# A change to a kernel

A Trainium2 kernel in Tile. Each change is traced through the code before it is run; then its result is given, and at the end why.

## The inputs

From the reference program:

~~~python
kernel_name = 'mk_cond_seq_d1_seqx_r2_8a3083'
~~~

The reference program's inputs, by name, type and shape:

~~~text
x: float32 [2, 2048, 512]
cond_1024: float32 [2, 512]
L0_cond_g1: float32 [512]
L0_cond_g2: float32 [512]
L0_cond_w_qkv: float32 [512, 1536]
L0_cond_b_qkv: float32 [1536]
L0_cond_w_ao: float32 [512, 512]
L0_cond_b_ao: float32 [512]
L0_cond_w_fc: float32 [512, 4096]
L0_cond_b_fc: float32 [4096]
L0_cond_w_fo: float32 [2048, 512]
L0_cond_b_fo: float32 [512]
L0_cond_w_t1: float32 [512, 1024]
L0_cond_b_t1: float32 [1024]
L0_cond_w_t2: float32 [512, 2048]
L0_cond_b_t2: float32 [2048]
~~~

## The kernel

This version passes the check below.

~~~python
import math
from contextlib import ExitStack
import numpy as np
import concourse.bass as bass
import concourse.tile as tile
from concourse import mybir
from concourse.masks import make_identity
from concourse._compat import with_exitstack
F32 = mybir.dt.float32
AF = mybir.ActivationFunctionType
ALU = mybir.AluOpType
AX = mybir.AxisListType
PSUM = bass.MemoryType.PSUM
P = 128
B, T, D, H = 2, 2048, 512, 16
HD = D // H
DFF = 4 * D
EPS = float(np.finfo(np.float32).eps)
KC = D // P
TB = 512
NB = T // TB
NT = TB // P
NKT = T // P
NG = D // P
NF = DFF // P
C_BQK = 0
C_G1 = C_BQK + 2 * KC
C_G2 = C_G1 + KC
C_BT1 = C_G2 + KC
C_BT2 = C_BT1 + 2 * KC
C_BFC = C_BT2 + 4 * KC
C_COND = C_BFC + 2 * NF
NCOL = C_COND + B * KC
@with_exitstack
def tile_cond_block(
    ctx: ExitStack,
    tc: tile.TileContext,
    x: bass.AP,
    cols: bass.AP,
    rows: bass.AP,
    w_qkv: bass.AP,
    w_ao: bass.AP,
    w_fc: bass.AP,
    w_fo: bass.AP,
    w_t1: bass.AP,
    w_t2: bass.AP,
    cos_t: bass.AP,
    sin_t: bass.AP,
    rot: bass.AP,
    out: bass.AP,
):
    nc = tc.nc
    mm = nc.tensor.matmul
    const = ctx.enter_context(tc.tile_pool(name="const", bufs=1))
    xpool = ctx.enter_context(tc.tile_pool(name="xpool", bufs=NB))
    stat = ctx.enter_context(tc.tile_pool(name="stat", bufs=2))
    cv = const.tile([P, NCOL], F32, name="cv")
    nc.sync.dma_start(out=cv, in_=cols)
    ident = const.tile([P, P], F32, name="ident")
    make_identity(nc, ident)
    ones = const.tile([P, P], F32, name="ones")
    nc.vector.memset(ones, 1.0)
    epsc = const.tile([P, 1], F32, name="epsc")
    nc.vector.memset(epsc, EPS)
    mpad = []
    for i in range(2):
        m = const.tile([P, P], F32, name=f"mpad{i}")
        nc.vector.memset(m, 0.0)
        mpad.append(m)
    def load_x(b):
        tiles = []
        for j in range(NB):
            xt = xpool.tile([P, NT, D], F32, tag="x", name=f"x_{b}_{j}")
            nc.sync.dma_start(
                out=xt,
                in_=x[b, j * TB : (j + 1) * TB, :].rearrange("(t p) d -> p t d", p=P),
            )
            tiles.append(xt)
        return tiles
    gain = const.tile([P, 2, B, KC], F32, name="gain")
    shift = const.tile([P, 2, B, KC], F32, name="shift")
    with tc.tile_pool(name="tw", bufs=1) as tw, tc.tile_pool(
        name="tps", bufs=1, space=PSUM
    ) as tps:
        wt1 = tw.tile([P, KC, 2 * D], F32, name="wt1")
        nc.sync.dma_start(out=wt1, in_=w_t1.rearrange("(k p) n -> p k n", p=P))
        wt2 = []
        for i in range(4):
            w = tw.tile([P, KC, D], F32, name=f"wt2_{i}")
            nc.sync.dma_start(
                out=w,
                in_=w_t2[:, i * D : (i + 1) * D].rearrange("(k p) n -> p k n", p=P),
            )
            wt2.append(w)
        x_b = load_x(0)
        cond = cv[:, C_COND : C_COND + B * KC].rearrange("p (k b) -> p k b", b=B)
        ps1 = tps.tile([P, 2 * KC, B], F32, name="ps1")
        for n in range(2 * KC):
            for k in range(KC):
                mm(
                    ps1[:, n, :],
                    wt1[:, k, n * P : (n + 1) * P],
                    cond[:, k, :],
                    start=(k == 0),
                    stop=(k == KC - 1),
                )
        t1 = tw.tile([P, 2 * KC, B], F32, name="t1")
        nc.vector.tensor_tensor(
            t1,
            ps1,
            cv[:, C_BT1 : C_BT1 + 2 * KC].unsqueeze(2).to_broadcast([P, 2 * KC, B]),
            ALU.add,
        )
        sg1 = tw.tile([P, KC, B], F32, name="sg1")
        nc.scalar.activation(sg1, t1[:, KC:, :], AF.Sigmoid)
        nc.vector.tensor_tensor(sg1, sg1, t1[:, KC:, :], ALU.mult)
        nc.vector.tensor_tensor(sg1, sg1, t1[:, :KC, :], ALU.mult)
        ps2 = tps.tile([P, 4 * KC, B], F32, name="ps2")
        for n in range(4 * KC):
            for k in range(KC):
                mm(
                    ps2[:, n, :],
                    wt2[n // KC][:, k, (n % KC) * P : (n % KC + 1) * P],
                    sg1[:, k, :],
                    start=(k == 0),
                    stop=(k == KC - 1),
                )
        t2 = tw.tile([P, 4 * KC, B], F32, name="t2")
        nc.vector.tensor_tensor(
            t2,
            ps2,
            cv[:, C_BT2 : C_BT2 + 4 * KC].unsqueeze(2).to_broadcast([P, 4 * KC, B]),
            ALU.add,
        )
        for n in range(2):
            g = cv[:, C_G1 + n * KC : C_G1 + (n + 1) * KC]
            for b in range(B):
                nc.vector.tensor_copy(
                    shift[:, n, b, :], t2[:, 2 * n * KC : (2 * n + 1) * KC, b]
                )
                nc.vector.scalar_tensor_tensor(
                    gain[:, n, b, :],
                    t2[:, (2 * n + 1) * KC : (2 * n + 2) * KC, b],
                    1.0,
                    g,
                    ALU.add,
                    ALU.mult,
                )
    wao = const.tile([P, KC, D], F32, name="wao")
    brow = const.tile([P, 3, D], F32, name="brow")
    rotm = const.tile([P, P], F32, name="rotm")
    def mean_square(dst, src, pool, name):
        junk = pool.tile([P, D], F32, tag="xn", name=name)
        nc.scalar.activation(junk, src, AF.Square, accum_out=dst)
    def rstd_of(dst, ss):
        nc.scalar.activation(dst, ss, AF.Sqrt, bias=epsc, scale=1.0 / D)
        nc.vector.reciprocal(dst, dst)
    def modulate(hT, xt, t, rstd, n, b, pool, pspool, name):
        xn = pool.tile([P, D], F32, tag="xn", name=f"xn_{name}")
        nc.vector.tensor_scalar(xn, xt[:, t, :], rstd, None, ALU.mult)
        pt = pspool.tile([P, KC, P], F32, tag="tr", name=f"pt_{name}")
        for c in range(KC):
            nc.tensor.transpose(pt[:, c, :], xn[:, c * P : (c + 1) * P], ident)
        for c in range(KC):
            dst = hT[c][:, t * P : (t + 1) * P]
            if c % 2 == 0:
                nc.vector.tensor_scalar(
                    dst,
                    pt[:, c, :],
                    gain[:, n, b, c : c + 1],
                    shift[:, n, b, c : c + 1],
                    ALU.mult,
                    ALU.add,
                )
            else:
                nc.vector.tensor_scalar(
                    dst,
                    pt[:, c, :],
                    gain[:, n, b, c : c + 1],
                    shift[:, n, b, c : c + 1],
                    ALU.mult,
                    ALU.add,
                )
    for b in range(B):
        if b > 0:
            x_b = load_x(b)
        ss2 = stat.tile([P, NB * NT], F32, tag="ss2", name=f"ss2_{b}")
        with tc.tile_pool(name=f"qkv{b}", bufs=1) as qkvp:
            qT = [
                qkvp.tile([P, NG, TB], F32, name=f"qT_{b}_{j}") for j in range(NB)
            ]
            kT = [
                qkvp.tile([P, NG, TB], F32, name=f"kT_{b}_{j}") for j in range(NB)
            ]
            v = [qkvp.tile([P, NT, D], F32, name=f"v_{b}_{j}") for j in range(NB)]
            with tc.tile_pool(name=f"a1_{b}", bufs=1) as wp, tc.tile_pool(
                name=f"a2_{b}", bufs=2
            ) as ap, tc.tile_pool(name=f"a3_{b}", bufs=3) as ap3, tc.tile_pool(
                name=f"ah_{b}", bufs=6
            ) as hp, tc.tile_pool(name=f"aps_{b}", bufs=2, space=PSUM) as aps:
                wqkv = []
                for i in range(3):
                    w = wp.tile([P, KC, D], F32, name=f"wqkv_{b}_{i}")
                    nc.sync.dma_start(
                        out=w,
                        in_=w_qkv[:, i * D : (i + 1) * D].rearrange(
                            "(k p) n -> p k n", p=P
                        ),
                    )
                    wqkv.append(w)
                    if b == 0 and i == 0:
                        nc.sync.dma_start(out=rotm, in_=rot)
                        nc.sync.dma_start(out=brow, in_=rows.partition_broadcast(P))
                hTs, tabs, rstds = {}, {}, {}
                def start_block(j):
                    ct = ap.tile([P, TB], F32, tag="cos", name=f"cos_{b}_{j}")
                    nc.sync.dma_start(out=ct, in_=cos_t[:, j * TB : (j + 1) * TB])
                    st = ap.tile([P, TB], F32, tag="sin", name=f"sin_{b}_{j}")
                    nc.sync.dma_start(out=st, in_=sin_t[:, j * TB : (j + 1) * TB])
                    tabs[j] = (ct, st)
                    ss = stat.tile([P, NT], F32, tag="ss", name=f"ss_{b}_{j}")
                    for t in range(NT):
                        mean_square(
                            ss[:, t : t + 1], x_b[j][:, t, :], ap3, f"sq_{b}_{j}_{t}"
                        )
                    rstds[j] = stat.tile([P, NT], F32, tag="rs", name=f"rs_{b}_{j}")
                    rstd_of(rstds[j], ss)
                    hTs[j] = [
                        hp.tile([P, TB], F32, tag="hT", name=f"hT_{b}_{j}_{c}")
                        for c in range(KC)
                    ]
                def norm_tile(j, t):
                    modulate(
                        hTs[j],
                        x_b[j],
                        t,
                        rstds[j][:, t : t + 1],
                        0,
                        b,
                        ap3,
                        aps,
                        f"a_{b}_{j}_{t}",
                    )
                    nc.gpsimd.tensor_tensor(
                        x_b[j][:, t, :], x_b[j][:, t, :], brow[:, 1, :], ALU.add
                    )
                def rotate(j, n, qs):
                    ct, st = tabs[j]
                    pr = aps.tile([P, TB], F32, tag="pr", name=f"pr_{b}_{j}_{n}")
                    mm(pr, rotm, qs, start=True, stop=True)
                    tt = ap.tile([P, TB], F32, tag="tt", name=f"tt_{b}_{j}_{n}")
                    nc.vector.tensor_tensor(tt, pr, st, ALU.mult)
                    nc.gpsimd.tensor_tensor(qs, qs, ct, ALU.mult)
                    dst = (qT if n < NG else kT)[j][:, n % NG, :]
                    nc.vector.tensor_tensor(dst, qs, tt, ALU.add)
                start_block(0)
                for t in range(NT):
                    norm_tile(0, t)
                for j in range(NB):
                    hT = hTs[j]
                    pend = None
                    for n in range(2 * NG):
                        pq = aps.tile([P, TB], F32, tag="pq", name=f"pq_{b}_{j}_{n}")
                        for k in range(KC):
                            mm(
                                pq,
                                wqkv[n // NG][:, k, (n % NG) * P : (n % NG + 1) * P],
                                hT[k],
                                start=(k == 0),
                                stop=(k == KC - 1),
                            )
                        qs = ap3.tile([P, TB], F32, tag="qs", name=f"qs_{b}_{j}_{n}")
                        nc.scalar.activation(
                            qs, pq, AF.Identity, bias=cv[:, C_BQK + n : C_BQK + n + 1]
                        )
                        if pend is not None:
                            rotate(j, *pend)
                        pend = (n, qs)
                    for t in range(NT):
                        pv = aps.tile([P, D], F32, tag="pv", name=f"pv_{b}_{j}_{t}")
                        for k in range(KC):
                            mm(
                                pv,
                                hT[k][:, t * P : (t + 1) * P],
                                wqkv[2][:, k, :],
                                start=(k == 0),
                                stop=(k == KC - 1),
                            )
                        nc.vector.tensor_tensor(v[j][:, t, :], pv, brow[:, 0, :], ALU.add)
                        if t == 0:
                            rotate(j, *pend)
                            if j + 1 < NB:
                                start_block(j + 1)
                    if j + 1 < NB:
                        for t in range(NT):
                            norm_tile(j + 1, t)
            with tc.tile_pool(name=f"b2_{b}", bufs=2) as bp, tc.tile_pool(
                name=f"b4_{b}", bufs=4
            ) as bp4, tc.tile_pool(
                name=f"bsc_{b}", bufs=2, space=PSUM
            ) as psc, tc.tile_pool(
                name=f"bacc_{b}", bufs=1, space=PSUM
            ) as pacc:
                if b == 0:
                    nc.sync.dma_start(
                        out=wao, in_=w_ao.rearrange("(k p) n -> p k n", p=P)
                    )
                scale = 1.0 / math.sqrt(HD)
                blocks = [(qb, g) for qb in range(NB) for g in range(NG)]
                negms, attnTs = {}, {}
                def max_steps(qb, g):
                    nm = f"{b}_{qb}_{g}"
                    negm = bp.tile([P, TB], F32, tag="negm", name=f"negm_{nm}")
                    pm = bp.tile([P, NT, 4, NB], F32, tag="pm", name=f"pm_{nm}")
                    negms[qb, g] = negm
                    steps = []
                    def partial(qt, kb, half):
                        tiles = []
                        for j in (2 * half, 2 * half + 1):
                            r = slice(32 * j, 32 * j + 32)
                            pp = psc.tile([P, TB], F32, tag="p1", name=f"p1_{nm}_{qt}_{kb}_{j}")
                            mm(
                                pp,
                                qT[qb][r, g, qt * P : (qt + 1) * P],
                                kT[kb][r, g, :],
                                start=True,
                                stop=True,
                            )
                            tiles.append((j, pp))
                        for j, pp in tiles:
                            nc.vector.tensor_reduce(
                                pm[:, qt, j, kb : kb + 1], pp, AX.X, ALU.max
                            )
                        if kb == NB - 1 and half == 1:
                            nc.vector.tensor_reduce(
                                mpad[qt % 2].rearrange("p (j r) -> p j r", r=32)[:, :, 0],
                                pm[:, qt],
                                AX.X,
                                ALU.max,
                                negate=True,
                            )
                    def turn(qt):
                        pp = psc.tile([P, TB], F32, tag="p1", name=f"pt_{nm}_{qt}")
                        nc.tensor.transpose(pp[:, :P], mpad[qt % 2], ident)
                        nc.vector.tensor_copy(negm[:, qt * P : (qt + 1) * P], pp[:, :P])
                    for qt in range(NT):
                        for kb in range(NB):
                            for half in range(2):
                                steps.append(lambda a=(qt, kb, half): partial(*a))
                                if qt > 0 and kb == 0 and half == 1:
                                    steps.append(lambda q=qt - 1: turn(q))
                    steps.append(lambda: turn(NT - 1))
                    return steps
                def project(qb, t):
                    py = psc.tile([P, D], F32, tag="p1", name=f"py_{b}_{qb}_{t}")
                    for c in range(KC):
                        mm(
                            py,
                            attnTs[qb][:, c, t * P : (t + 1) * P],
                            wao[:, c, :],
                            start=(c == 0),
                            stop=(c == KC - 1),
                        )
                    xt = x_b[qb][:, t, :]
                    nc.vector.tensor_tensor(xt, py, xt, ALU.add)
                    i = qb * NT + t
                    mean_square(ss2[:, i : i + 1], xt, bp, f"sq2_{b}_{i}")
                def weigh(qb, g, kt, pts, acc):
                    po, psum = acc
                    for j in range(4):
                        h0 = (4 * g + j) * HD
                        mm(
                            po[32 * j : 32 * j + 32, :],
                            v[kt // NT][:, kt % NT, h0 : h0 + HD],
                            pts[j // 2][:, j % 2, :],
                            start=(kt == 0),
                            stop=(kt == NKT - 1),
                        )
                    for j in range(4):
                        mm(
                            psum[32 * j : 32 * j + 32, :],
                            ones[:, :32],
                            pts[j // 2][:, j % 2, :],
                            start=(kt == 0),
                            stop=(kt == NKT - 1),
                        )
                def finish(qb, g, acc):
                    po, psum = acc
                    nm = f"{b}_{qb}_{g}"
                    if g == 0:
                        attnTs[qb] = bp.tile(
                            [P, NG, TB], F32, tag="attnT", name=f"attnT_{b}_{qb}"
                        )
                    os = bp.tile([P, TB], F32, tag="os", name=f"os_{nm}")
                    rs = bp.tile([P, TB], F32, tag="rsum", name=f"rsum_{nm}")
                    nc.scalar.copy(os, po)
                    nc.vector.tensor_copy(rs, psum)
                    nc.vector.reciprocal(rs, rs)
                    nc.gpsimd.tensor_tensor(attnTs[qb][:, g, :], os, rs, ALU.mult)
                for s in max_steps(*blocks[0]):
                    s()
                last = None
                for i, (qb, g) in enumerate(blocks):
                    steps = max_steps(*blocks[i + 1]) if i + 1 < len(blocks) else []
                    if g == 0 and qb > 0:
                        steps += [lambda a=(qb - 1, t): project(*a) for t in range(NT)]
                    steps.reverse()
                    def step():
                        if steps:
                            steps.pop()()
                    nm = f"{b}_{qb}_{g}"
                    for kt in range(NKT):
                        if last is not None:
                            weigh(*last)
                            if kt == 0:
                                finish(last[0], last[1], last[4])
                        step()
                        if kt == 0:
                            acc = (
                                pacc.tile([P, TB], F32, tag="po", name=f"po_{nm}"),
                                pacc.tile([P, TB], F32, tag="psum", name=f"psum_{nm}"),
                            )
                        scs = [
                            psc.tile([P, 2, TB], F32, tag="sc", name=f"sc_{nm}_{kt}_{a}")
                            for a in range(2)
                        ]
                        kk = slice((kt % NT) * P, (kt % NT + 1) * P)
                        for j in range(4):
                            r = slice(32 * j, 32 * j + 32)
                            mm(
                                scs[j // 2][:, j % 2, :],
                                kT[kt // NT][r, g, kk],
                                qT[qb][r, g, :],
                                start=True,
                                stop=False,
                            )
                        step()
                        for j in range(4):
                            r = slice(32 * j, 32 * j + 1)
                            mm(
                                scs[j // 2][:, j % 2, :],
                                ones[r, :],
                                negms[qb, g][r, :],
                                start=False,
                                stop=True,
                            )
                        pts = []
                        for a in range(2):
                            pt = bp4.tile(
                                [P, 2, TB], F32, tag="pt", name=f"pt_{nm}_{kt}_{a}"
                            )
                            nc.scalar.activation(pt, scs[a], AF.Exp, scale=scale)
                            pts.append(pt)
                        step()
                        last = (qb, g, kt, pts, acc)
                    while steps:
                        step()
                weigh(*last)
                finish(last[0], last[1], last[4])
                for t in range(NT):
                    project(NB - 1, t)
        with tc.tile_pool(name=f"c1_{b}", bufs=1) as wp, tc.tile_pool(
            name=f"c2_{b}", bufs=2
        ) as cp, tc.tile_pool(name=f"c3_{b}", bufs=3) as cp3, tc.tile_pool(
            name=f"ch_{b}", bufs=6
        ) as hp, tc.tile_pool(name=f"cu_{b}", bufs=NF + 1) as up, tc.tile_pool(
            name=f"cps_{b}", bufs=2, space=PSUM
        ) as cps:
            wfc, wfo = {}, []
            for i in range(4):
                for i2 in (i, 4 + i):
                    w = wp.tile([P, KC, D], F32, name=f"wfc_{b}_{i2}")
                    nc.sync.dma_start(
                        out=w,
                        in_=w_fc[:, i2 * D : (i2 + 1) * D].rearrange(
                            "(k p) n -> p k n", p=P
                        ),
                    )
                    wfc[i2] = w
            for i in range(4):
                w = wp.tile([P, KC, D], F32, name=f"wfo_{b}_{i}")
                nc.sync.dma_start(
                    out=w,
                    in_=w_fo[i * D : (i + 1) * D, :].rearrange("(k p) n -> p k n", p=P),
                )
                wfo.append(w)
            rstd2 = stat.tile([P, NB * NT], F32, tag="rs2", name=f"rs2_{b}")
            rstd_of(rstd2, ss2)
            hTs = {}
            def norm_tile2(j, t):
                if t == 0:
                    hTs[j] = [
                        hp.tile([P, TB], F32, tag="hT", name=f"gT_{b}_{j}_{c}")
                        for c in range(KC)
                    ]
                i = j * NT + t
                modulate(
                    hTs[j], x_b[j], t, rstd2[:, i : i + 1], 1, b, cp3, cps, f"c_{b}_{i}"
                )
                nc.gpsimd.tensor_tensor(
                    x_b[j][:, t, :], x_b[j][:, t, :], brow[:, 2, :], ALU.add
                )
            for t in range(NT):
                norm_tile2(0, t)
            for j in range(NB):
                hT = hTs[j]
                us = []
                for f in range(NF):
                    pa = cps.tile([P, TB], F32, tag="pa", name=f"pa_{b}_{j}_{f}")
                    pg = cps.tile([P, TB], F32, tag="pg", name=f"pg_{b}_{j}_{f}")
                    for pd, w in ((pg, wfc[4 + f // 4]), (pa, wfc[f // 4])):
                        for k in range(KC):
                            mm(
                                pd,
                                w[:, k, (f % 4) * P : (f % 4 + 1) * P],
                                hT[k],
                                start=(k == 0),
                                stop=(k == KC - 1),
                            )
                    ba = cv[:, C_BFC + f : C_BFC + f + 1]
                    bg = cv[:, C_BFC + NF + f : C_BFC + NF + f + 1]
                    sg = cp.tile([P, TB], F32, tag="sg", name=f"sg_{b}_{j}_{f}")
                    nc.scalar.activation(sg, pg, AF.Sigmoid, bias=bg)
                    nc.vector.scalar_tensor_tensor(sg, pg, bg, sg, ALU.add, ALU.mult)
                    u = up.tile([P, TB], F32, tag="u", name=f"u_{b}_{j}_{f}")
                    nc.vector.scalar_tensor_tensor(u, pa, ba, sg, ALU.add, ALU.mult)
                    us.append(u)
                for t in range(NT):
                    po = cps.tile([P, D], F32, tag="tr", name=f"pf_{b}_{j}_{t}")
                    for f in range(NF):
                        mm(
                            po,
                            us[f][:, t * P : (t + 1) * P],
                            wfo[f // 4][:, f % 4, :],
                            start=(f == 0),
                            stop=(f == NF - 1),
                        )
                    nc.vector.tensor_tensor(
                        x_b[j][:, t, :], po, x_b[j][:, t, :], ALU.add
                    )
                    if j + 1 < NB:
                        norm_tile2(j + 1, t)
                nc.sync.dma_start(
                    out=out[b, j * TB : (j + 1) * TB, :].rearrange(
                        "(t p) d -> p t d", p=P
                    ),
                    in_=x_b[j],
                )
def _rope_tables():
    f32 = np.float32
    inv = f32(1.0) / np.power(f32(10000.0), np.arange(0, HD, 2, dtype=f32) / f32(HD))
    ang = np.arange(T, dtype=f32)[:, None] * inv[None, :].astype(f32)
    chan = (np.arange(P) % HD) // 2
    rot = np.zeros((P, P), f32)
    i = np.arange(0, P, 2)
    rot[i + 1, i] = -1.0
    rot[i, i + 1] = 1.0
    cos, sin = (np.ascontiguousarray(f(ang).astype(f32).T[chan]) for f in (np.cos, np.sin))
    return cos, sin, rot
def kernel(**inputs):
    import concourse.bacc as _bacc
    from concourse.bass_utils import run_bass_kernel_spmd as _run
    w = {k.removeprefix("L0_cond_"): np.ascontiguousarray(v) for k, v in inputs.items()}
    def chunks(v):
        return v.reshape(-1, P).T
    cond = w["cond_1024"].T.reshape(KC, P, B).transpose(1, 0, 2).reshape(P, KC * B)
    cols = np.concatenate(
        [
            chunks(w["b_qkv"][: 2 * D]),
            chunks(w["g1"]),
            chunks(w["g2"]),
            chunks(w["b_t1"]),
            chunks(w["b_t2"]),
            chunks(w["b_fc"]),
            cond,
        ],
        axis=1,
    )
    rows = np.stack([w["b_qkv"][2 * D :], w["b_ao"], w["b_fo"]])
    cos, sin, rot = _rope_tables()
    given = {
        "x": w["x"],
        "cols": cols,
        "rows": rows,
        "w_qkv": w["w_qkv"],
        "w_ao": w["w_ao"],
        "w_fc": w["w_fc"],
        "w_fo": w["w_fo"],
        "w_t1": w["w_t1"],
        "w_t2": w["w_t2"],
        "cos": cos,
        "sin": sin,
        "rot": rot,
    }
    nc = _bacc.Bacc("TRN2", target_bir_lowering=False, num_devices=1)
    arrays, args = {}, []
    for name, a in given.items():
        a = np.ascontiguousarray(a)
        arrays[f"in_{name}_dram"] = a
        args.append(
            nc.dram_tensor(
                f"in_{name}_dram", a.shape, mybir.dt.from_np(a.dtype), kind="ExternalInput"
            ).ap()
        )
    args.append(nc.dram_tensor("out_0_dram", (B, T, D), F32, kind="ExternalOutput").ap())
    with tile.TileContext(nc) as tc:
        tile_cond_block(tc, *args)
    r = _run(nc, [arrays], core_ids=[0])
    return r.results[0]["out_0_dram"]
~~~

## The check

Each version is built for the chip and then run in the instruction-level simulator with its race detector on. The run must end, and the outputs must be finite and agree with the reference within bounds. A version can fail by a data race, a semaphore race, a deadlock, NaN or inf, wrong values, a read of memory that it has not written, or a refusal by the build. The simulator fills memory that was never written with NaN and refuses most reads of bytes that still belong to an earlier tile. Tile gives a tile its slot at its first write; tiles of one tag take their slots in the order in which the code first writes them, while other ready work may be reordered; a deadlock over slots is found when the kernel is built.

## Change 1, to the kernel above

~~~diff
--- before.py
+++ after.py
@@ -52,31 +52,14 @@
     nc = tc.nc
     mm = nc.tensor.matmul
     const = ctx.enter_context(tc.tile_pool(name="const", bufs=1))
-    xpool = ctx.enter_context(tc.tile_pool(name="xpool", bufs=NB))
+    xq = ctx.enter_context(tc.tile_pool(name="xq", bufs=NB + 1))
     stat = ctx.enter_context(tc.tile_pool(name="stat", bufs=2))
     cv = const.tile([P, NCOL], F32, name="cv")
     nc.sync.dma_start(out=cv, in_=cols)
     ident = const.tile([P, P], F32, name="ident")
     make_identity(nc, ident)
-    ones = const.tile([P, P], F32, name="ones")
-    nc.vector.memset(ones, 1.0)
     epsc = const.tile([P, 1], F32, name="epsc")
     nc.vector.memset(epsc, EPS)
-    mpad = []
-    for i in range(2):
-        m = const.tile([P, P], F32, name=f"mpad{i}")
-        nc.vector.memset(m, 0.0)
-        mpad.append(m)
-    def load_x(b):
-        tiles = []
-        for j in range(NB):
-            xt = xpool.tile([P, NT, D], F32, tag="x", name=f"x_{b}_{j}")
-            nc.sync.dma_start(
-                out=xt,
-                in_=x[b, j * TB : (j + 1) * TB, :].rearrange("(t p) d -> p t d", p=P),
-            )
-            tiles.append(xt)
-        return tiles
     gain = const.tile([P, 2, B, KC], F32, name="gain")
     shift = const.tile([P, 2, B, KC], F32, name="shift")
     with tc.tile_pool(name="tw", bufs=1) as tw, tc.tile_pool(
@@ -92,7 +75,6 @@
                 in_=w_t2[:, i * D : (i + 1) * D].rearrange("(k p) n -> p k n", p=P),
             )
             wt2.append(w)
-        x_b = load_x(0)
         cond = cv[:, C_COND : C_COND + B * KC].rearrange("p (k b) -> p k b", b=B)
         ps1 = tps.tile([P, 2 * KC, B], F32, name="ps1")
         for n in range(2 * KC):
@@ -163,31 +145,20 @@
             nc.tensor.transpose(pt[:, c, :], xn[:, c * P : (c + 1) * P], ident)
         for c in range(KC):
             dst = hT[c][:, t * P : (t + 1) * P]
-            if c % 2 == 0:
-                nc.vector.tensor_scalar(
-                    dst,
-                    pt[:, c, :],
-                    gain[:, n, b, c : c + 1],
-                    shift[:, n, b, c : c + 1],
-                    ALU.mult,
-                    ALU.add,
-                )
-            else:
-                nc.vector.tensor_scalar(
-                    dst,
-                    pt[:, c, :],
-                    gain[:, n, b, c : c + 1],
-                    shift[:, n, b, c : c + 1],
-                    ALU.mult,
-                    ALU.add,
-                )
+            nc.vector.tensor_scalar(
+                dst,
+                pt[:, c, :],
+                gain[:, n, b, c : c + 1],
+                shift[:, n, b, c : c + 1],
+                ALU.mult,
+                ALU.add,
+            )
     for b in range(B):
-        if b > 0:
-            x_b = load_x(b)
+        x1 = []
         ss2 = stat.tile([P, NB * NT], F32, tag="ss2", name=f"ss2_{b}")
         with tc.tile_pool(name=f"qkv{b}", bufs=1) as qkvp:
             qT = [
-                qkvp.tile([P, NG, TB], F32, name=f"qT_{b}_{j}") for j in range(NB)
+                xq.tile([P, NG, TB], F32, tag="xq", name=f"qT_{b}_{j}") for j in range(NB)
             ]
             kT = [
                 qkvp.tile([P, NG, TB], F32, name=f"kT_{b}_{j}") for j in range(NB)
@@ -211,8 +182,16 @@
                     if b == 0 and i == 0:
                         nc.sync.dma_start(out=rotm, in_=rot)
                         nc.sync.dma_start(out=brow, in_=rows.partition_broadcast(P))
-                hTs, tabs, rstds = {}, {}, {}
+                x_b, hTs, tabs, rstds = {}, {}, {}, {}
                 def start_block(j):
+                    xt = ap.tile([P, NT, D], F32, tag="x", name=f"x_{b}_{j}")
+                    nc.sync.dma_start(
+                        out=xt,
+                        in_=x[b, j * TB : (j + 1) * TB, :].rearrange(
+                            "(t p) d -> p t d", p=P
+                        ),
+                    )
+                    x_b[j] = xt
                     ct = ap.tile([P, TB], F32, tag="cos", name=f"cos_{b}_{j}")
                     nc.sync.dma_start(out=ct, in_=cos_t[:, j * TB : (j + 1) * TB])
                     st = ap.tile([P, TB], F32, tag="sin", name=f"sin_{b}_{j}")
@@ -240,9 +219,6 @@
                         ap3,
                         aps,
                         f"a_{b}_{j}_{t}",
-                    )
-                    nc.gpsimd.tensor_tensor(
-                        x_b[j][:, t, :], x_b[j][:, t, :], brow[:, 1, :], ALU.add
                     )
                 def rotate(j, n, qs):
                     ct, st = tabs[j]
@@ -294,174 +270,167 @@
                     if j + 1 < NB:
                         for t in range(NT):
                             norm_tile(j + 1, t)
-            with tc.tile_pool(name=f"b2_{b}", bufs=2) as bp, tc.tile_pool(
+            with tc.tile_pool(name=f"bs_{b}", bufs=8) as bs, tc.tile_pool(
                 name=f"b4_{b}", bufs=4
-            ) as bp4, tc.tile_pool(
-                name=f"bsc_{b}", bufs=2, space=PSUM
-            ) as psc, tc.tile_pool(
-                name=f"bacc_{b}", bufs=1, space=PSUM
-            ) as pacc:
+            ) as bp4, tc.tile_pool(name=f"b2_{b}", bufs=2) as bp, tc.tile_pool(
+                name=f"bps4_{b}", bufs=4, space=PSUM
+            ) as ps4, tc.tile_pool(
+                name=f"bps2_{b}", bufs=2, space=PSUM
+            ) as ps2, tc.tile_pool(
+                name=f"bps1_{b}", bufs=1, space=PSUM
+            ) as ps1:
                 if b == 0:
                     nc.sync.dma_start(
                         out=wao, in_=w_ao.rearrange("(k p) n -> p k n", p=P)
                     )
                 scale = 1.0 / math.sqrt(HD)
-                blocks = [(qb, g) for qb in range(NB) for g in range(NG)]
-                negms, attnTs = {}, {}
-                def max_steps(qb, g):
-                    nm = f"{b}_{qb}_{g}"
-                    negm = bp.tile([P, TB], F32, tag="negm", name=f"negm_{nm}")
-                    pm = bp.tile([P, NT, 4, NB], F32, tag="pm", name=f"pm_{nm}")
-                    negms[qb, g] = negm
-                    steps = []
-                    def partial(qt, kb, half):
-                        tiles = []
-                        for j in (2 * half, 2 * half + 1):
+                class Unit:
+                    def __init__(self, qt, g):
+                        self.qt, self.g, self.nm = qt, g, f"{b}_{qt}_{g}"
+                        self.s = [
+                            bs.tile([P, T], F32, tag="s", name=f"s_{self.nm}_{j}")
+                            for j in range(4)
+                        ]
+                        self.pm = bp.tile([P, 4, NB], F32, tag="pm", name=f"pm_{self.nm}")
+                    def scores(self, kb):
+                        q, qs = qT[self.qt // NT], (self.qt % NT) * P
+                        pps = []
+                        for j in range(4):
                             r = slice(32 * j, 32 * j + 32)
-                            pp = psc.tile([P, TB], F32, tag="p1", name=f"p1_{nm}_{qt}_{kb}_{j}")
+                            pp = ps4.tile(
+                                [P, TB], F32, tag="sc", name=f"sc_{self.nm}_{kb}_{j}"
+                            )
                             mm(
                                 pp,
-                                qT[qb][r, g, qt * P : (qt + 1) * P],
-                                kT[kb][r, g, :],
+                                q[r, self.g, qs : qs + P],
+                                kT[kb][r, self.g, :],
                                 start=True,
                                 stop=True,
                             )
-                            tiles.append((j, pp))
-                        for j, pp in tiles:
-                            nc.vector.tensor_reduce(
-                                pm[:, qt, j, kb : kb + 1], pp, AX.X, ALU.max
-                            )
-                        if kb == NB - 1 and half == 1:
-                            nc.vector.tensor_reduce(
-                                mpad[qt % 2].rearrange("p (j r) -> p j r", r=32)[:, :, 0],
-                                pm[:, qt],
-                                AX.X,
+                            pps.append(pp)
+                        for j, pp in enumerate(pps):
+                            nc.vector.tensor_scalar(
+                                self.s[j][:, kb * TB : (kb + 1) * TB],
+                                pp,
+                                scale,
+                                None,
+                                ALU.mult,
                                 ALU.max,
-                                negate=True,
-                            )
-                    def turn(qt):
-                        pp = psc.tile([P, TB], F32, tag="p1", name=f"pt_{nm}_{qt}")
-                        nc.tensor.transpose(pp[:, :P], mpad[qt % 2], ident)
-                        nc.vector.tensor_copy(negm[:, qt * P : (qt + 1) * P], pp[:, :P])
-                    for qt in range(NT):
-                        for kb in range(NB):
-                            for half in range(2):
-                                steps.append(lambda a=(qt, kb, half): partial(*a))
-                                if qt > 0 and kb == 0 and half == 1:
-                                    steps.append(lambda q=qt - 1: turn(q))
-                    steps.append(lambda: turn(NT - 1))
-                    return steps
-                def project(qb, t):
-                    py = psc.tile([P, D], F32, tag="p1", name=f"py_{b}_{qb}_{t}")
+                                accum_out=self.pm[:, j, kb : kb + 1],
+                            )
+                    def softmax(self):
+                        nm = self.nm
+                        negm = bp.tile([P, 4], F32, tag="negm", name=f"negm_{nm}")
+                        nc.vector.tensor_reduce(negm, self.pm, AX.X, ALU.max, negate=True)
+                        rs = bp.tile([P, 4], F32, tag="rs", name=f"rs_{nm}")
+                        for j in range(4):
+                            nc.scalar.activation(
+                                self.s[j],
+                                self.s[j],
+                                AF.Exp,
+                                bias=negm[:, j : j + 1],
+                                accum_out=rs[:, j : j + 1],
+                            )
+                        nc.vector.reciprocal(rs, rs)
+                        self.rb = bp.tile([P, 4, HD], F32, tag="rb", name=f"rb_{nm}")
+                        nc.gpsimd.tensor_copy(
+                            self.rb, rs.unsqueeze(2).to_broadcast([P, 4, HD])
+                        )
+                    def turn(self, kt):
+                        tp = ps2.tile([P, 4, P], F32, tag="tp", name=f"tp_{self.nm}_{kt}")
+                        for j in range(4):
+                            nc.tensor.transpose(
+                                tp[:, j, :], self.s[j][:, kt * P : (kt + 1) * P], ident
+                            )
+                        pt = bp4.tile([P, 4, P], F32, tag="pt", name=f"pt_{self.nm}_{kt}")
+                        if kt < NKT // 2:
+                            nc.scalar.copy(pt, tp)
+                        else:
+                            nc.vector.tensor_copy(pt, tp)
+                        return pt
+                    def weigh(self, kt, pt):
+                        if kt == 0:
+                            self.po = ps1.tile([P, P], F32, tag="po", name=f"po_{self.nm}")
+                        for j in range(4):
+                            h0 = (4 * self.g + j) * HD
+                            mm(
+                                self.po[32 * j : 32 * j + 32, :],
+                                v[kt // NT][:, kt % NT, h0 : h0 + HD],
+                                pt[:, j, :],
+                                start=(kt == 0),
+                                stop=(kt == NKT - 1),
+                            )
+                    def spread(self):
+                        pr = ps1.tile([P, P], F32, tag="pm", name=f"pr_{self.nm}")
+                        mm(
+                            pr,
+                            self.rb.rearrange("p j d -> p (j d)"),
+                            ident,
+                            start=True,
+                            stop=True,
+                        )
+                        self.rt = bp.tile([P, P], F32, tag="rt", name=f"rt_{self.nm}")
+                        nc.scalar.copy(self.rt, pr)
+                    def finish(self):
+                        nc.vector.tensor_tensor(
+                            attnTs[self.qt][:, self.g, :], self.po, self.rt, ALU.mult
+                        )
+                def project(qt):
+                    j, t = divmod(qt, NT)
+                    py = ps1.tile([P, D], F32, tag="pm", name=f"py_{b}_{qt}")
                     for c in range(KC):
                         mm(
                             py,
-                            attnTs[qb][:, c, t * P : (t + 1) * P],
+                            attnTs[qt][:, c, :],
                             wao[:, c, :],
                             start=(c == 0),
                             stop=(c == KC - 1),
                         )
-                    xt = x_b[qb][:, t, :]
-                    nc.vector.tensor_tensor(xt, py, xt, ALU.add)
-                    i = qb * NT + t
-                    mean_square(ss2[:, i : i + 1], xt, bp, f"sq2_{b}_{i}")
-                def weigh(qb, g, kt, pts, acc):
-                    po, psum = acc
-                    for j in range(4):
-                        h0 = (4 * g + j) * HD
-                        mm(
-                            po[32 * j : 32 * j + 32, :],
-                            v[kt // NT][:, kt % NT, h0 : h0 + HD],
-                            pts[j // 2][:, j % 2, :],
-                            start=(kt == 0),
-                            stop=(kt == NKT - 1),
-                        )
-                    for j in range(4):
-                        mm(
-                            psum[32 * j : 32 * j + 32, :],
-                            ones[:, :32],
-                            pts[j // 2][:, j % 2, :],
-                            start=(kt == 0),
-                            stop=(kt == NKT - 1),
-                        )
-                def finish(qb, g, acc):
-                    po, psum = acc
-                    nm = f"{b}_{qb}_{g}"
+                    if t == 0:
+                        x1.append(xq.tile([P, NT, D], F32, tag="xq", name=f"x1_{b}_{j}"))
+                    xt = x1[j][:, t, :]
+                    nc.vector.tensor_tensor(xt, py, xrs[qt], ALU.add)
+                    nc.scalar.activation(
+                        xrs[qt], xt, AF.Square, accum_out=ss2[:, qt : qt + 1]
+                    )
+                attnTs, xrs = {}, {}
+                units = [(qt, g) for qt in range(NKT) for g in range(NG)]
+                cur = Unit(*units[0])
+                for kb in range(NB):
+                    cur.scores(kb)
+                cur.softmax()
+                prev = None
+                for i, (qt, g) in enumerate(units):
                     if g == 0:
-                        attnTs[qb] = bp.tile(
-                            [P, NG, TB], F32, tag="attnT", name=f"attnT_{b}_{qb}"
-                        )
-                    os = bp.tile([P, TB], F32, tag="os", name=f"os_{nm}")
-                    rs = bp.tile([P, TB], F32, tag="rsum", name=f"rsum_{nm}")
-                    nc.scalar.copy(os, po)
-                    nc.vector.tensor_copy(rs, psum)
-                    nc.vector.reciprocal(rs, rs)
-                    nc.gpsimd.tensor_tensor(attnTs[qb][:, g, :], os, rs, ALU.mult)
-                for s in max_steps(*blocks[0]):
-                    s()
-                last = None
-                for i, (qb, g) in enumerate(blocks):
-                    steps = max_steps(*blocks[i + 1]) if i + 1 < len(blocks) else []
-                    if g == 0 and qb > 0:
-                        steps += [lambda a=(qb - 1, t): project(*a) for t in range(NT)]
-                    steps.reverse()
-                    def step():
-                        if steps:
-                            steps.pop()()
-                    nm = f"{b}_{qb}_{g}"
+                        attnTs[qt] = bp.tile(
+                            [P, NG, P], F32, tag="attnT", name=f"attnT_{b}_{qt}"
+                        )
+                        xr = bp.tile([P, D], F32, tag="xr", name=f"xr_{b}_{qt}")
+                        nc.sync.dma_start(out=xr, in_=x[b, qt * P : (qt + 1) * P, :])
+                        nc.gpsimd.tensor_tensor(xr, xr, brow[:, 1, :], ALU.add)
+                        xrs[qt] = xr
+                    nxt = Unit(*units[i + 1]) if i + 1 < len(units) else None
+                    pend = None
                     for kt in range(NKT):
-                        if last is not None:
-                            weigh(*last)
-                            if kt == 0:
-                                finish(last[0], last[1], last[4])
-                        step()
-                        if kt == 0:
-                            acc = (
-                                pacc.tile([P, TB], F32, tag="po", name=f"po_{nm}"),
-                                pacc.tile([P, TB], F32, tag="psum", name=f"psum_{nm}"),
-                            )
-                        scs = [
-                            psc.tile([P, 2, TB], F32, tag="sc", name=f"sc_{nm}_{kt}_{a}")
-                            for a in range(2)
-                        ]
-                        kk = slice((kt % NT) * P, (kt % NT + 1) * P)
-                        for j in range(4):
-                            r = slice(32 * j, 32 * j + 32)
-                            mm(
-                                scs[j // 2][:, j % 2, :],
-                                kT[kt // NT][r, g, kk],
-                                qT[qb][r, g, :],
-                                start=True,
-                                stop=False,
-                            )
-                        step()
-                        for j in range(4):
-                            r = slice(32 * j, 32 * j + 1)
-                            mm(
-                                scs[j // 2][:, j % 2, :],
-                                ones[r, :],
-                                negms[qb, g][r, :],
-                                start=False,
-                                stop=True,
-                            )
-                        pts = []
-                        for a in range(2):
-                            pt = bp4.tile(
-                                [P, 2, TB], F32, tag="pt", name=f"pt_{nm}_{kt}_{a}"
-                            )
-                            nc.scalar.activation(pt, scs[a], AF.Exp, scale=scale)
-                            pts.append(pt)
-                        step()
-                        last = (qb, g, kt, pts, acc)
-                    while steps:
-                        step()
-                weigh(*last)
-                finish(last[0], last[1], last[4])
-                for t in range(NT):
-                    project(NB - 1, t)
+                        pt = cur.turn(kt)
+                        if nxt is not None and kt % 2 == 0 and kt < 2 * NB:
+                            nxt.scores(kt // 2)
+                        if pend is not None:
+                            cur.weigh(*pend)
+                        pend = (kt, pt)
+                        if kt == 1:
+                            cur.spread()
+                        if kt == 4 and g == 0 and qt > 0:
+                            project(qt - 1)
+                        if nxt is not None and kt == 2 * NB - 1:
+                            nxt.softmax()
+                    cur.weigh(*pend)
+                    cur.finish()
+                    cur = nxt
+                project(NKT - 1)
         with tc.tile_pool(name=f"c1_{b}", bufs=1) as wp, tc.tile_pool(
             name=f"c2_{b}", bufs=2
-        ) as cp, tc.tile_pool(name=f"c3_{b}", bufs=3) as cp3, tc.tile_pool(
+        ) as cp, tc.tile_pool(
             name=f"ch_{b}", bufs=6
         ) as hp, tc.tile_pool(name=f"cu_{b}", bufs=NF + 1) as up, tc.tile_pool(
             name=f"cps_{b}", bufs=2, space=PSUM
@@ -495,10 +464,10 @@
                     ]
                 i = j * NT + t
                 modulate(
-                    hTs[j], x_b[j], t, rstd2[:, i : i + 1], 1, b, cp3, cps, f"c_{b}_{i}"
+                    hTs[j], x1[j], t, rstd2[:, i : i + 1], 1, b, cp, cps, f"c_{b}_{i}"
                 )
                 nc.gpsimd.tensor_tensor(
-                    x_b[j][:, t, :], x_b[j][:, t, :], brow[:, 2, :], ALU.add
+                    x1[j][:, t, :], x1[j][:, t, :], brow[:, 2, :], ALU.add
                 )
             for t in range(NT):
                 norm_tile2(0, t)
@@ -536,7 +505,7 @@
                             stop=(f == NF - 1),
                         )
                     nc.vector.tensor_tensor(
-                        x_b[j][:, t, :], po, x_b[j][:, t, :], ALU.add
+                        x1[j][:, t, :], po, x1[j][:, t, :], ALU.add
                     )
                     if j + 1 < NB:
                         norm_tile2(j + 1, t)
@@ -544,7 +513,7 @@
                     out=out[b, j * TB : (j + 1) * TB, :].rearrange(
                         "(t p) d -> p t d", p=P
                     ),
-                    in_=x_b[j],
+                    in_=x1[j],
                 )
 def _rope_tables():
     f32 = np.float32
~~~

### Trace

1. The diff, hunk by hunk.
 - Setup: `xpool` becomes `xq`, `bufs=NB + 1` = 5. `ones`, `mpad` and `load_x` go.
 - `tw` block: `x_b = load_x(0)` goes.
 - `modulate`: two identical branches merge.
 - `qT` moves from `qkvp` to `xq` with `tag="xq"`; `x1 = []` appears.
 - `start_block` loads `x_b[j]` into `ap`, tag `x`, 2 slots; the gpsimd bias add leaves `norm_tile`.
 - Attention is rewritten around `Unit`: SBUF pools `bs` 8, `bp4` 4, `bp` 2; PSUM pools `ps4`, `ps2`, `ps1`.
 - MLP: `cp3` goes, `xn` moves to `cp`, and `x_b` becomes `x1`.

2. Do removed names survive? `ones` and `mpad` were read only in the removed attention code. `cp3` was read only in `norm_tile2`, which now passes `cp`. `x_b` is a dict filled in `start_block(j)` before `mean_square` and `norm_tile(j)` read it. The names `ps1` and `ps2` first hold tiles in the `tw` block and are rebound as pools later; the uses of the tiles precede the rebinding and sit in no closure.

3. SBUF, in bytes per partition. Const: 320 + 512 + 32 + 64 + 64 + 8192 + 6144 + 512 = 15840; `stat` is about 384; `xq` is 5 x 8192 = 40960.
 - QKV phase: `kT` and `v` 65536, weights 24576, `ap` 2 x (8192 + 3 x 2048) = 28672, `ap3` 12288, `hp` 12288: total 200544.
 - Attention: 65536 for `kT` and `v`, `s` 8 x 8192 = 65536, `pt` 8192, `bp` 2 x (2048 + 2048 + 512 + 512 + 64 + 32 + 32) = 10496: total 206944.
 - MLP: weights 12 x 8192 = 98304, `cp` 2 x (2048 + 2048) = 8192, `hp` 12288, `up` 17 x 2048 = 34816: total 210784.
 The Trainium skill gives 224 KiB less 16 KiB, about 208 KiB. The MLP leaves about 2,000. The old QKV phase stood at 17376 + 384 + 32768 + 98304 + 24576 + 36864 = 210272 and built, so the new peak is 512 bytes higher. It fits, with little room.

4. PSUM banks in attention. `sc` [P,512] fp32 is one bank x 4, `tp` [P,4,128] one bank x 2, `po` and `pm` one each: 8 of 8. The four score matmuls sit in row tiles 0, 32, 64 and 96, and each writes its own `sc` tile, hence its own bank. No two row tiles share a bank, which is the case Tile would not order.

5. Can `xq` starve? For b=0, `qT_0_0..3` take four slots and `x1_0_0` takes the fifth at `project(0)`, emitted in unit (1,0) at kt=4. `x1_0_1` is first written by `project(4)`, emitted at qt=5. `qT[0]` serves qt 0..3 and its last read is `scores(3)` of unit (3,3), emitted during unit (3,2). `x1_0_2` at qt=9 needs `qT[1]`, last used for qt=7; `x1_0_3` at qt=13 needs `qT[2]`, last used for qt=11. Each release precedes its request in the code. For b=1, `qT_1_0` finds the one slot left by `qT_0_3`, and the others wait for the `out` DMAs of `x1_0_j`, emitted earlier and needing no `xq` slot. No cycle.

6. `s` slots. Unit i holds 4 of 8. `nxt.scores(0)` at kt=0 of unit i first writes unit i+1's four tiles. The other four belonged to unit i-1, whose last reads are the transposes of `turn(15)`, emitted before unit i's loop. At the last unit `nxt` is None and all guards hold.

7. One-slot PSUM tags. `po` is first written by `weigh(0)`, emitted at kt=1, after the previous `finish()` read the older one. `pm` alternates `pr` at kt=1, copied out by `nc.scalar.copy(self.rt, pr)`, and `py` at kt=4, read by the residual add. Each drain stands before the next first write.

8. Two-slot tags in `bp`. `xr_{qt}` is last touched by `project(qt)` in unit (qt+1,0), and `xr_{qt+2}` comes later. `attnT_{qt+1}` is written at `finish` of (qt+1,0), after `project(qt)`; all four `g` columns of `attnTs[qt]` are filled by then. `rb` of unit i+1 is written at kt=7 of unit i, while unit i's `rb` was read at kt=1. `tp` and `pt` (2 and 4 slots) outlive the one-trip `pend` delay.

9. Score arithmetic. `scores(kb)` writes columns kb*512 to kb*512+511 of each `s[j]`, so kb 0..3 fills 2048 before `softmax`. Is `scale, None, ALU.mult, ALU.max, accum_out=...` legal with no second scalar? It reads as op1 naming the accumulator's reduction. `tensor_scalar` does have an accumulator form by the Trainium skill's Vector engine page; the pages do not state the meaning of op1 there. Any shift shared by a row cancels in the softmax, so a seed of 0 in the max would not bias the result. The operand is one PSUM input with fp32 output to SBUF.

10. `softmax`. `negm` [P,4] is minus the largest already scaled score; `Exp` with `bias=negm[:, j:j+1]` therefore needs no scale, and sums go to `rs[:, j]`. In place on the same elements. `rb` [P,4,32] repeats 1/sum on gpsimd, all operands in SBUF.

11. Orientation. `turn` gives `tp[key, j, q]`; `weigh` gives `po[32j+d, q]`, with start per column quadrant, each in its own zero region. Would the four start flags erase one another? By the Trainium skill's PSUM page a first matmul clears only the quadrants it writes, so they stay independent. `spread` multiplies `rb` transposed by `ident`: `pr[32j+d, q]` = 1/sum of head j, query q. `finish` has one PSUM and one SBUF input. `project` contracts channel chunk c with `wao[:, c, :]`, so rows are tokens qt*128 onward, matching `xr`.

12. Residual and statistics. `xr` gets `brow[:, 1, :]` before `project` adds `py`. `Square` then overwrites `xrs[qt]` after the add read it, and fills `ss2[:, qt]` for qt 0..15, all before `rstd_of(rstd2, ss2)`. The index j*NT+t equals qt. The MLP reads `x1[j][:, t, :]`, all four t written. The removed `norm_tile` add has its replacement here.

13. Weighing. No slot cycle, unwritten read or bank clash appears. The riskiest accesses are the `xq` reuse, closed by `project(4)` standing after the last `qT[0]` scores, and the accumulating `tensor_scalar`, where builder acceptance is not fully shown. The MLP space total is tight but under the limit. A pass is forecast.

Verdict before the run: it passes the check (chance of passing: 80 in 100).

### Result

The version passed the check.

## Why change 1 passed

A near version deadlocked:

~~~text
DeadlockException: Deadlock detected!
Tile xr_0_2_3090 (needed by I-3091, InstDMACopy from kernel.py::410) is waiting for a slot of tag 'xr' of pool 'b2_0' (bufs=2); all of that tag's slots are held by xr_0_0_1113, xr_0_1_2097.
Tile x1_0_0_2202 (needed by I-2203, InstTensorTensor from kernel.py::392) is waiting for a slot of tag 'xq' of pool 'xq' (bufs=4); all of that tag's slots are held by qT_0_0_214, qT_0_1_215, qT_0_2_216, qT_0_3_217.
Tile pr_0_1_1_2390 (needed by I-2391, InstMatmult from kernel.py::365) is waiting for a slot of tag 'pm' of pool 'bps1_0' (bufs=1); all of that tag's slots are held by py_0_0_2197.
[cut]
~~~

From that version to this one:

~~~diff
--- before.py
+++ after.py
@@ -53,5 +53,5 @@
     mm = nc.tensor.matmul
     const = ctx.enter_context(tc.tile_pool(name="const", bufs=1))
-    xq = ctx.enter_context(tc.tile_pool(name="xq", bufs=NB))
+    xq = ctx.enter_context(tc.tile_pool(name="xq", bufs=NB + 1))
     stat = ctx.enter_context(tc.tile_pool(name="stat", bufs=2))
     cv = const.tile([P, NCOL], F32, name="cv")
@@ -391,7 +391,6 @@
                     xt = x1[j][:, t, :]
                     nc.vector.tensor_tensor(xt, py, xrs[qt], ALU.add)
-                    junk = bp.tile([P, D], F32, tag="sq", name=f"sq2_{b}_{qt}")
                     nc.scalar.activation(
-                        junk, xt, AF.Square, accum_out=ss2[:, qt : qt + 1]
+                        xrs[qt], xt, AF.Square, accum_out=ss2[:, qt : qt + 1]
                     )
                 attnTs, xrs = {}, {}
@@ -432,5 +431,5 @@
         with tc.tile_pool(name=f"c1_{b}", bufs=1) as wp, tc.tile_pool(
             name=f"c2_{b}", bufs=2
-        ) as cp, tc.tile_pool(name=f"c3_{b}", bufs=3) as cp3, tc.tile_pool(
+        ) as cp, tc.tile_pool(
             name=f"ch_{b}", bufs=6
         ) as hp, tc.tile_pool(name=f"cu_{b}", bufs=NF + 1) as up, tc.tile_pool(
@@ -466,5 +465,5 @@
                 i = j * NT + t
                 modulate(
-                    hTs[j], x1[j], t, rstd2[:, i : i + 1], 1, b, cp3, cps, f"c_{b}_{i}"
+                    hTs[j], x1[j], t, rstd2[:, i : i + 1], 1, b, cp, cps, f"c_{b}_{i}"
                 )
                 nc.gpsimd.tensor_tensor(
~~~

The place most likely to break is the shared tag `xq`. It holds the four `qT` tiles and then the `x1` tiles, and `project(0)` first writes `x1_0_0` in unit (1,0) at `kt == 4`. At that point `qT_0_0` is still needed: its last read is `scores(3)` of unit (3,3), emitted during unit (3,2).

`bufs=NB + 1` closes this. Four slots hold `qT_0_0` to `qT_0_3` and the fifth takes `x1_0_0`. `x1_0_1` first needs a slot at `project(4)` in unit (5,0), after the last `qT_0_0` read. The later tiles follow the same pattern, at `project(8)` and `project(12)`.

The near version had `bufs=NB`. Its message shows `x1_0_0` waiting while all four slots are held by the `qT` tiles. The residual add could not run, so `py_0_0` kept the one `pm` slot that `pr_0_1_1` needed, and `xr_0_0` stayed held against `xr_0_2`. Likely the stuck `pr_0_1_1` then blocks the way to the scores that would free `qT_0_0`; the message is cut before closing that cycle.

The deciding rule comes from the code's slot counts and the message. The other hunks only recover space: by count, the fifth slot without them gives 211040 bytes in attention and 212832 in the MLP, against about 208 KiB (not run).

The trace in hindsight. Step 5 decided it: the fifth slot takes `x1_0_0`, and "Each release precedes its request in the code" holds on recount. The byte totals of step 3 also recount: 200544, 206944 and 210784.

Step 7 is false in "`pm` alternates `pr` at kt=1": `spread` runs in every unit, `project` inside the loop only when `g == 0 and qt > 0`, so there are four `pr` tiles for each `py`. Its closure stands, since each tile is drained before the next first write.

Step 9 left the accumulator's `op1` meaning open; the result settles that the build accepts `ALU.max` with no second scalar and that the simulated values agree. It settles nothing about the chip. Step 9 also credits the wrong page: the Vector engine page speaks of an accumulator output without naming `tensor_scalar`, and it is the SBUF and PSUM pages that name that form.

To carry over. When a change lets tiles of a later stage share a tag with tiles still being read, find the first write of the later tile and the last read of each earlier one in emission order, and count whether a free slot exists at that write. Here one slot beyond `NB` was the difference between a deadlock and a pass.
